# A change to a kernel

A Trainium2 kernel in raw Bass. Each change is traced through the code before it is run; then its result is given, and at the end why.

## The inputs

From the reference program:

~~~python
kernel_name = 'mk_gnn_preln_d4_gnn_r8_7b6047'
~~~

The reference program's inputs, by name, type and shape:

~~~text
x: float32 [6250, 128]
src: int32 [200000]
dst: int32 [200000]
edge_attr_20: float32 [200000, 20]
edge_type_64: int32 [200000]
edge_weight1: float32 [200000, 1]
L0_gnn_W1: float32 [128, 128]
L0_gnn_b1: float32 [128]
L0_gnn_W2: float32 [128, 128]
L0_gnn_b2: float32 [128]
L1_gnn_W_in: float32 [128, 128]
L1_gnn_W_f1: float32 [20, 128]
L1_gnn_b_f1: float32 [128]
L1_gnn_W_f2: float32 [128, 128]
L1_gnn_b_f2: float32 [128]
L1_gnn_W_o1: float32 [128, 128]
L1_gnn_b_o1: float32 [128]
L1_gnn_W_o2: float32 [128, 128]
L1_gnn_b_o2: float32 [128]
L2_gnn_Wl: float32 [128, 128]
L2_gnn_bl: float32 [128]
L2_gnn_Wr: float32 [128, 128]
L2_gnn_br: float32 [128]
L2_gnn_We: float32 [1, 128]
L2_gnn_att: float32 [128]
L2_gnn_bias_out: float32 [128]
L2_gnn_bn_gamma: float32 [128]
L2_gnn_bn_beta: float32 [128]
L3_gnn_rel_embed_weight: float32 [64, 128]
L3_gnn_W: float32 [128, 128]
~~~

## The kernel

This version passes the check below. Parts that the changes do not touch are left out, as marked.

~~~python
from contextlib import ExitStack
import concourse.bass as bass
from concourse import mybir
F32 = mybir.dt.float32
BF16 = mybir.dt.bfloat16
I32 = mybir.dt.int32
ALU = mybir.AluOpType
ACT = mybir.ActivationFunctionType
AX = mybir.AxisListType.X
P = 128
NODES = 6250
D = 128
EDGES = 200000
# ... lines 14 to 16 left out
WIN = (NODES + P - 1) // P
# ... lines 18 to 20 left out
GE = KG * P
U = 4
NG = (EDGES // GE + 1 + WIN + U - 1) // U * U
# ... lines 24 to 37 left out
NL = NG + 2 * U
GP = NL // KG
class Since:
# ... lines 41 to 44 left out
    def passed(self, n, *sems):
        for sem in sems:
            self.counts[sem.name] = self(sem) + n
def flat(ap):
    return ap.rearrange("p a b -> p (a b)")
def program(nc, x, src, dst, attr, etype, weight, W1, b1, W2, b2, W_in, W_f1, b_f1, W_f2, b_f2,
            W_o1, b_o1, W_o2, b_o2, Wl, bl, Wr, br, We, att, bias_out, bn_g, bn_b, rel, WT3, out):
    since = Since()
# ... lines 53 to 61 left out
    with top:
# ... lines 63 to 139 left out
        k.nc, k.since, k.link, k.chain, k.linked, k.sem, k.sb, k.pb = nc, since, link, chain, linked, sem, sb, pb
# ... lines 141 to 157 left out
        k.stage = {n: sem(n) for n in (
            "staged", "turned", "turned_sb", "multiplied", "epilogued", "bulk_act", "bulk_pe",
            "rel_ready", "onehot_ready", "onehot_turned", "onehotT_ready", "summed", "added", "row_used",
            "attr_turned", "attrT_ready", "hidden_ready", "soft1", "soft2", "soft3", "soft4", "soft_ready",
            "filter_ready", "far_ready", "biased", "message_ready", "index_ready", "meta_ready",
            "edge_term", "in1", "in2", "in3", "product", "scores", "diagonal", "spread", "group_max",
            "new_max", "part1", "part2", "part3", "part4", "max_ready", "shrink_in", "shrink", "max_kept",
            "own_max", "below", "clipped", "expd", "prob_ready")}
# ... lines 166 to 204 left out
def pack_edges(k):
    nc, link, sem, sb = k.nc, k.link, k.sem, k.sb
    with ExitStack() as own:
# ... lines 208 to 211 left out
        at = sb(own, "at", [P, 2, JC * RBF])
# ... lines 213 to 290 left out
        for o in range(2):
# ... lines 292 to 323 left out
            k.since.passed(NCH, hot_ready, hot_used)
# ... lines 325 to 359 left out
                    link(dve, nc.vector.tensor_tensor(past[:, :, :], gi[:, :].unsqueeze(2).to_broadcast([GP, KG, WIN]),
                                                      upto[0:GP, 0:WIN].unsqueeze(1).to_broadcast([GP, KG, WIN]), ALU.is_ge))
                    link(dve, nc.vector.tensor_reduce(gw[o][:, :], past[:, :, :], AX, ALU.add))
                    link(dve, nc.vector.scalar_tensor_tensor(groups[:, 0:WIN], groups[:, 0:WIN], -float(GE),
                                                             count[o][:, 0:WIN], ALU.mult, ALU.add))
                    link(dve, nc.vector.tensor_tensor(took[:, :, :], past[:, :, :],
                                                      groups[0:GP, 0:WIN].unsqueeze(1).to_broadcast([GP, KG, WIN]), ALU.mult))
                    link(dve, nc.vector.tensor_reduce(gs[o][:, :], took[:, :, :], AX, ALU.add))
                    link(dve, nc.vector.scalar_tensor_tensor(gs[o][:, :], gi[:, :], float(GE), gs[o][:, :], ALU.mult, ALU.add))
                    link(dve, nc.vector.tensor_scalar(gs[o][:, :], gs[o][:, :], float(EDGES), None, ALU.min))
                    link(dve, nc.vector.tensor_copy(gs_i[o][:, :], gs[o][:, :]))
                    link(dve, nc.vector.tensor_copy(gw_i[o][:, :], gw[o][:, :]))
                    link(dve, nc.vector.tensor_scalar(gb[o][:, :], gw[o][:, :], float(P), None, ALU.mult))
                nc.vector.tensor_copy(run[:, :], first[1][:, :]).then_inc(listed, 1)
            @block.sync
            def _(sp):
                sp.wait_ge(listed, 1)
                for o in range(2):
                    for i, t in enumerate((gw_i[o], gs_i[o])):
                        sp.dma_start(k.lists[o, i, :].rearrange("(p q) -> p q", p=GP), t[:, :]).then_inc(list_out, 16)
                    sp.dma_start(k.bases[o, :].rearrange("(p q) -> p q", p=GP), gb[o][:, :]).then_inc(list_out, 16)
                sp.wait_ge(list_out, 96)
                for o in range(2):
                    sp.dma_start(k.glist[o][:, :, :], k.lists[o, :, :].rearrange("(a i) g -> a i g", a=1)).then_inc(list_in, 16)
                    sp.dma_start(k.gbase[o][:, :], k.bases[o:o + 1, :].broadcast_to([P, NL])).then_inc(list_in, 16)
                sp.wait_ge(list_in, 64)
        pos = sb(own, "pos", [P, J])
        pos_i = sb(own, "pos_i", [P, J], I32)
        place = sb(own, "place", [P, T, WP])
        ranked, placed, based, own_place = (sem(n) for n in ("ranked", "placed", "based", "own_place"))
        pos_ready, pos_out = sem("pos_ready"), sem("pos_out")
        with nc.Block() as block:
            @block.vector
# ... lines 393 to 401 stand in the diff
                    dve.wait_ge(placed, c + 1)
                    nc.vector.tensor_tensor(run[:, :], run[:, :], k.psum[1][:, 0:WP], ALU.add).then_inc(based, 1)
                    nc.vector.tensor_tensor(place[:, :, :], place[:, :, :], hot[:, 0, :, :], ALU.mult).then_inc(own_place, 1)
                    dve.wait_ge(own_place, 2 * c + 1)
                    nc.vector.tensor_reduce(pos[:, cols(c)], place[:, :, :], AX, ALU.add).then_inc(own_place, 1)
                    dve.wait_ge(own_place, 2 * c + 2)
                    one_hot(1, cols(c + 1), 0).then_inc(hot_ready, 1)
                dve.wait_ge(hot_ready, h0 + NCH + 1)
                nc.vector.tensor_copy(pos_i[:, :], pos[:, :]).then_inc(pos_ready, 1)
            @block.tensor
            def _(pe):
# ... lines 413 to 419 stand in the diff
                        n = T - 1 - t
                        nc.tensor.matmul(k.psum[0][:, (t + 1) * WP:T * WP].rearrange("p (t w) -> p t w", w=WP),
                                         k.ones_b[:, :], hot[:, 0, t:t + 1, :].to_broadcast([P, n, WP]),
                                         start=False, stop=t == T - 2)
                    for t in range(T):
                        last = nc.tensor.matmul(k.psum[1][:, 0:WP], k.ones_b[:, :], hot[:, 0, t, :],
                                                start=t == 0, stop=t == T - 1)
                    last.then_inc(ranked, 1)
            @block.sync
            def _(sp):
                sp.wait_ge(pos_ready, 1)
                sp.dma_start(k.epos.rearrange("(p j) a -> p (j a)", p=P), pos_i[:, :]).then_inc(pos_out, 16)
                sp.wait_ge(pos_out, 16)
        k.since.passed(NCH + 1, hot_ready)
def load_nodes(k):
    nc, link, xs = k.nc, k.link, k.xs
    zeroed, x_in = k.sem("zeroed"), k.sem("x_in")
    k.valid = k.sb(k.top, "valid", [P, 1])
    valid_i = k.sb(k.top, "valid_i", [P, 1], I32)
    with nc.Block() as block:
        @block.vector
        def _(dve):
            nc.vector.memset(xs[:, WIN - 1, :], 0.0).then_inc(zeroed, 1)
            dve.wait_ge(x_in, 1)
            link(dve, nc.vector.tensor_copy(k.valid[:, :], valid_i[:, :]))
            link(dve, nc.vector.tensor_scalar(k.valid[:, :], k.valid[:, :], float(LAST), None, ALU.is_lt))
            link(dve, nc.vector.memset(k.near[:, WIN, :], 0.0))
        @block.gpsimd
        def _(pool):
            pool.iota(valid_i[:, :], pattern=[[0, 1]], base=0, channel_multiplier=1).then_inc(x_in, 1)
        @block.sync
        def _(sp):
            sp.wait_ge(zeroed, 1)
# ... lines 453 to 456 left out
def layernorm_relu(k):
# ... lines 458 to 480 left out
    k.since.passed(2, by_act)
def split_near(k, t):
    nc = k.nc
    with nc.Block() as block:
        @block.vector
        def _(dve):
            parts = [k.near[:, 0:WIN, i * D:(i + 1) * D] for i in range(3)]
            split3(nc, lambda ins: k.link(dve, ins), *parts, t[:, :, :], k.acc[:, 0:WIN, 0:D])
def publish(k, t, split):
    nc = k.nc
    if split:
        split_near(k, t)
    out = k.stored
    b = k.since(out)
    with nc.Block() as block:
        @block.sync
        def _(sp):
            if split:
                sp.dma_start(k.table3.rearrange("(w p) c -> p w c", p=P), k.near[:, :, :]).then_inc(out, 16)
                sp.wait_ge(out, b + 16)
            else:
                sp.dma_start(k.table[0:WIN * P, :].rearrange("(w p) c -> p w c", p=P), t[:, :, :]).then_inc(out, 16)
                sp.dma_start(k.table[WIN * P:WP * P, :], k.ones[:, :]).then_inc(out, 16)
                sp.wait_ge(out, b + 32)
    k.since.passed(16 if split else 32, out)
TILES = 7
def node_product(k, W, bias, src, dst, how, add=None):
    assert WIN % TILES == 0
    nc, n = k.nc, TILES * D
    staged, turned, turned_sb, multiplied, epilogued = (k.stage[x] for x in ("staged", "turned", "turned_sb", "multiplied", "epilogued"))
    s, t, ts, m, e = (k.since(x) for x in (staged, turned, turned_sb, multiplied, epilogued))
    all_banks = k.banks[:, :, :].rearrange("p b c -> p (b c)")
    w_sb = k.weights[W][0]
    row = k.rows[bias][0] if bias else None
    turns = WIN // TILES
# ... lines 516 to 525 stand in the diff
                    nc.vector.tensor_tensor(st, src[:, win, 0:D], add[:, win, 0:D], ALU.add).then_inc(staged, 1)
                ps = all_banks[:, 1024:1024 + n].rearrange("p (w d) -> p w d", d=D)
                dve.wait_ge(multiplied, m + i + 1)
                if how == "relu":
                    nc.vector.tensor_scalar(dst[:, win, :], ps, 0.0, None, ALU.max).then_inc(epilogued, 2)
                elif how == "copy":
                    nc.vector.tensor_scalar(dst[:, win, :], ps, 1.0, None, ALU.mult).then_inc(epilogued, 2)
                elif how == "add":
# ... lines 534 to 544 stand in the diff
                pe.wait_ge(staged, s + i + 1)
                for w in range(TILES):
                    last = nc.tensor.transpose(all_banks[:, w * D:(w + 1) * D], k.staging[:, w * D:(w + 1) * D], k.ident[:, :])
                last.then_inc(turned, 1)
                pe.wait_ge(turned_sb, ts + i + 1)
                for w in range(TILES):
                    o = all_banks[:, 1024 + w * D:1024 + (w + 1) * D]
                    last = nc.tensor.matmul(o, k.staging_t[:, w * D:(w + 1) * D], w_sb[:, :], start=True, stop=row is None)
                    if row is not None:
                        last = nc.tensor.matmul(o, k.ones[0:1, :], row[:, :], start=False, stop=True)
                last.then_inc(multiplied, 1)
        @block.scalar
        def _(act):
            with act.Fori(0, turns) as i:
# ... lines 559 to 565 stand in the diff
    nc, link, hs = k.nc, k.link, k.hs
    soft = k.acc[:, 0:WIN, 0:D]
    by_act = k.stage["bulk_act"]
    b = k.since(by_act)
    with nc.Block() as block:
        @block.scalar
        def _(act):
            nc.scalar.activation(soft, hs[:, :, :], ACT.Abs).then_inc(by_act, 1)
            act.wait_ge(by_act, b + 1)
            nc.scalar.activation(soft, soft, ACT.Exp, scale=-1.0).then_inc(by_act, 1)
            act.wait_ge(by_act, b + 2)
            nc.scalar.activation(soft, soft, ACT.Ln, bias=1.0).then_inc(by_act, 1)
        @block.vector
        def _(dve):
            dve.wait_ge(by_act, b + 3)
            link(dve, nc.vector.tensor_scalar(hs[:, :, :], hs[:, :, :], 0.0, -LOG2, ALU.max, ALU.add))
            link(dve, nc.vector.tensor_tensor(hs[:, :, :], hs[:, :, :], soft, ALU.add))
    k.since.passed(3, by_act)
def skewed(eng, *stages):
    most = max(lead for lead, _ in stages)
    for n in range(-most, 0):
        for lead, stage in stages:
            if n + lead >= 0:
                stage(0, n + lead)
    with eng.Fori(0, NG, U) as g:
        for u in range(U):
            for lead, stage in stages:
                stage(g, u + lead)
def landed(g, ahead, each=16):
    return g * (each // U) + (ahead // U + 1) * each
def per_slot(since, sems, each, lead):
    for u, sem in enumerate(sems):
        since.passed(each * (NG // U + (u < lead)), sem)
def window(eng, k, o, g):
# ... lines 600 to 602 left out
def segment_sums(k, o):
    nc, st = k.nc, k.stage
    rel_ready, onehot_ready, summed, added = (st[x] for x in ("rel_ready", "onehot_ready", "summed", "added"))
    width, key = (RW, C_DST) if o == 0 else (MW, M_SRC)
    records = k.erec if o == 0 else k.mrec
    s_rel, s_hot, s_sum, s_add = (k.since(x) for x in (rel_ready, onehot_ready, summed, added))
    s_row, s_pool = [k.since(x) for x in k.rows_in], [k.since(x) for x in k.pool_done]
    lead = 1
    with ExitStack() as own:
# ... lines 612 to 615 left out
        with nc.Block() as block:
# ... lines 617 to 625 left out
            if o == 0:
                @block.gpsimd
                def _(pool):
                    def gather(g, a):
                        pool.wait_ge(k.rows_in[a], s_row[a] + landed(g, a))
                        pool.wait_ge(summed, s_sum + g + a + 1)
                        pool.sem_inc(k.begun, 1)
# ... lines 633 to 639 left out
            def _(dve):
                nc.vector.memset(k.acc[:, :, :], 0.0).then_inc(added, 2)
# ... lines 642 to 651 left out
                def add(g, a):
                    w = window(dve, k, o, g + a)
                    dve.wait_ge(summed, s_sum + U + g + a + 1)
                    dve.wait_ge(added, s_add + 2 + g + a)
                    nc.vector.tensor_tensor(k.acc[:, w, 0:D], k.psum[a % 2][:, 0:D].unsqueeze(1), k.acc[:, w, 0:D],
                                            ALU.add).then_inc(added, 1)
                skewed(dve, (lead, one_hot), (0, add))
            @block.tensor
            def _(pe):
                pe.sem_inc(summed, U)
                def total(g, a):
                    pe.wait_ge(onehot_ready, s_hot + g + a + 1)
                    pe.wait_ge(added, s_add + g + a + 1)
# ... lines 665 to 673 left out
    k.since.passed(NG + lead, rel_ready, onehot_ready)
    k.since.passed(NG + U, summed)
    k.since.passed(NG + 2, added)
# ... lines 677 to 679 left out
def filter_messages(k):
    nc, st = k.nc, k.stage
    names = ("rel_ready", "onehot_ready", "onehot_turned", "onehotT_ready", "attr_turned", "attrT_ready", "hidden_ready",
             "soft1", "soft2", "soft3", "soft4", "soft_ready", "filter_ready", "far_ready", "biased", "index_ready",
             "message_ready")
    (rel_ready, onehot_ready, onehot_turned, onehotT_ready, attr_turned, attrT_ready, hidden_ready, soft1, soft2, soft3,
     soft4, soft_ready, filter_ready, far_ready, biased, index_ready, message_ready) = (st[x] for x in names)
    at = {st[x].name: k.since(st[x]) for x in names}
# ... lines 688 to 690 left out
    with ExitStack() as own:
# ... lines 692 to 703 left out
        padded = k.sem("padded")
        with nc.Block() as block:
            @block.sync
            def _(sp):
                sp.wait_ge(padded, 2)
                sp.dma_start(k.mrec[EDGES:EP, :].rearrange("(p j) c -> p j c", j=8), pad[:, :, :]).then_inc(padded, 16)
                def load(g, a):
                    u = a % U
                    sp.wait_ge(message_ready, at[message_ready.name] + g + a + 1)
                    e0 = first_edge(sp, k, 0, g + a)
                    sp.dma_start(rows[:, u, :, :].rearrange("p q c -> p (q c)"),
                                 k.erec[bass.ds(e0, GE), :].rearrange("(p q) c -> p (q c)", q=KG)).then_inc(k.rows_in[u], 16)
                    sp.dma_start(pos[:, u, :], k.epos[bass.ds(e0, GE), :].rearrange("(p q) c -> p (q c)", q=KG))\
                        .then_inc(k.rows_in[u], 16)
                skewed(sp, (2, load))
                sp.wait_ge(padded, 18)
            @block.gpsimd
            def _(pool):
                def scatter(g, a):
                    pool.wait_ge(message_ready, at[message_ready.name] + U + g + a + 1)
                    pool.sem_inc(k.begun, 1)
                    for q in range(KG):
                        pool.indirect_dma_start(
                            k.mrec[:, :], bass.IndirectOffsetOnAxis(ap=index[:, a, q:q + 1], axis=0), msg[:, a, q, :], None,
                            bounds_check=EDGES - 1, oob_is_err=False).then_inc(k.pool_done[a], 16)
                skewed(pool, (0, scatter))
                for u in range(U):
                    pool.wait_ge(k.pool_done[u], s_pool[u] + 16 * KG * NG // U)
            @block.vector
            def _(dve):
                nc.vector.memset(pad[:, :, :], 0.0).then_inc(padded, 1)
                dve.wait_ge(padded, 1)
                nc.vector.memset(pad_i[:, :, M_SRC:M_SRC + 1], NOWHERE).then_inc(padded, 1)
# ... lines 737 to 742 stand in the diff
                    nc.vector.tensor_scalar(rel[:, u, :], rows[:, u, :, C_DST].bitcast(I32), k.gbase[0][:, bass.ds(g + a, 1)],
                                            None, ALU.subtract).then_inc(rel_ready, 1)
                    dve.wait_ge(rel_ready, at[rel_ready.name] + g + a + 1)
                    for q in range(KG):
                        last = nc.vector.tensor_scalar(hot[:, u, q, :], k.iota_b[:, :], rel[:, u, q:q + 1], None, ALU.is_equal)
                    last.then_inc(onehot_ready, 1)
                def softplus(g, a):
                    b = a % 2
                    dve.wait_ge(soft1, at[soft1.name] + g + a + 1)
                    nc.vector.tensor_scalar(sp_t[:, b, :], hidden_ps[b], k.bf1[:, :], 0.0, ALU.add, ALU.max).then_inc(soft4, 1)
                    dve.wait_ge(soft4, at[soft4.name] + g + a + 1)
                    dve.wait_ge(soft3, at[soft3.name] + g + a + 1)
                    nc.vector.scalar_tensor_tensor(sp_t[:, b, :], sp_t[:, b, :], -LOG2, soft[:, b, :], ALU.add, ALU.add)\
# ... lines 756 to 764 stand in the diff
                    dve.wait_ge(filter_ready, at[filter_ready.name] + g + a + 1)
                    dve.wait_ge(message_ready, at[message_ready.name] + U + g + a)
                    nc.vector.tensor_tensor(tmp[:, :, :], filter_ps[b].rearrange("p (q d) -> p q d", d=D),
                                            b_f2[:, :].unsqueeze(1).to_broadcast([P, KG, D]), ALU.add).then_inc(biased, 1)
                    dve.wait_ge(biased, at[biased.name] + g + a + 1)
                    dve.wait_ge(far_ready, at[far_ready.name] + g + a + 1)
                    for q in range(KG):
                        last = nc.vector.scalar_tensor_tensor(msg[:, u, q, 0:D], tmp[:, q, :], rows[:, u, q, C_WT:C_WT + 1],
                                                              far_ps[b][:, q * D:(q + 1) * D], ALU.mult, ALU.mult)
                    last.then_inc(message_ready, 1)
                skewed(dve, (2, one_hot), (1, softplus), (0, message))
            @block.scalar
            def _(act):
                act.sem_inc(onehotT_ready, 1)
                act.sem_inc(attrT_ready, 1)
                def turn(g, a):
                    u, b = a % U, a % 2
                    act.wait_ge(onehot_turned, at[onehot_turned.name] + g + a + 1)
                    nc.scalar.activation(hot_t[:, u, :], hot_ps, ACT.Copy).then_inc(onehotT_ready, 1)
                    act.wait_ge(attr_turned, at[attr_turned.name] + g + a + 1)
                    nc.scalar.activation(attr_t[:, b, :], attr_ps, ACT.Copy).then_inc(attrT_ready, 1)
                    act.wait_ge(hidden_ready, at[hidden_ready.name] + g + a + 1)
                    nc.scalar.activation(soft[:, b, :], hidden_ps[b], ACT.Abs, bias=k.bf1[:, :]).then_inc(soft1, 1)
                    act.wait_ge(soft1, at[soft1.name] + g + a + 1)
                    nc.scalar.activation(soft[:, b, :], soft[:, b, :], ACT.Exp, scale=-1.0).then_inc(soft2, 1)
                    act.wait_ge(soft2, at[soft2.name] + g + a + 1)
                    nc.scalar.activation(soft[:, b, :], soft[:, b, :], ACT.Ln, bias=1.0).then_inc(soft3, 1)
                skewed(act, (2, turn))
            @block.tensor
            def _(pe):
                def turn(g, a):
                    u = a % U
                    pe.wait_ge(onehot_ready, at[onehot_ready.name] + g + a + 1)
                    pe.wait_ge(onehotT_ready, at[onehotT_ready.name] + g + a + 1)
                    for q in range(KG):
                        last = nc.tensor.transpose(hot_ps[:, q * P:(q + 1) * P], hot[:, u, q, :], k.ident_b[:, :])
                    last.then_inc(onehot_turned, 1)
                    pe.wait_ge(attrT_ready, at[attrT_ready.name] + g + a + 1)
                    for q in range(KG):
                        last = nc.tensor.transpose(attr_ps[:, q * P:(q + 1) * P], rows[:, u, q, 0:RBF], k.ident[:, :])
                    last.then_inc(attr_turned, 1)
                def filters(g, a):
                    b = a % 2
                    pe.wait_ge(soft_ready, at[soft_ready.name] + 2 + g + a + 1)
                    pe.wait_ge(message_ready, at[message_ready.name] + U - 1 + g + a)
                    for q in range(KG):
                        last = nc.tensor.matmul(filter_ps[b][:, q * D:(q + 1) * D], sp_t[:, b, q * P:(q + 1) * P], w_f2[:, :],
                                                start=True, stop=True)
                    last.then_inc(filter_ready, 1)
                    near_rows(pe, k, 0, g + a, far_ps[b], hot_t[:, a % U, :], onehotT_ready, at[onehotT_ready.name] + 1 + g + a + 1)\
                        .then_inc(far_ready, 1)
                def hidden(g, a):
                    b = a % 2
                    pe.wait_ge(attrT_ready, at[attrT_ready.name] + 1 + g + a + 1)
                    pe.wait_ge(soft_ready, at[soft_ready.name] + g + a + 1)
                    nc.tensor.matmul(hidden_ps[b], k.w_f1[:, :], attr_t[:, b, :], start=True, stop=True).then_inc(hidden_ready, 1)
                skewed(pe, (2, turn), (1, filters), (2, hidden))
    since = k.since
    since.passed(NG + 2, rel_ready, onehot_ready, onehot_turned, attr_turned, hidden_ready, soft1, soft2, soft3)
# ... lines 824 to 830 stand in the diff
def near_rows(pe, k, o, g, ps, hot_t, ready, value, stop=True):
    nc = k.nc
    w = window(pe, k, o, g)
    pe.wait_ge(ready, value)
    for q in range(KG):
        for part in range(3):
            last = nc.tensor.matmul(ps[:, q * D:(q + 1) * D], hot_t[:, q * P:(q + 1) * P], k.near[:, w, part * D:(part + 1) * D]
                                    .rearrange("p a d -> p (a d)"), start=part == 0, stop=stop and part == 2)
    return last
def attention(k, layer):
    nc, st, o = k.nc, k.stage, layer
    names = ("rel_ready", "onehot_ready", "onehot_turned", "onehotT_ready", "edge_term", "far_ready", "in1", "in2", "in3",
             "product", "scores", "diagonal", "spread", "group_max", "new_max", "shrink_in", "part1", "part2", "part3", "part4",
             "max_ready", "max_kept", "shrink", "own_max", "below", "clipped", "expd", "prob_ready", "summed", "added")
    (rel_ready, onehot_ready, onehot_turned, onehotT_ready, edge_term, near_ready, in1, in2, in3, product, scores, diagonal,
     spread, group_max, new_max, shrink_in, part1, part2, part3, part4, max_ready, max_kept, shrink, own_max, below, clipped,
     expd, prob_ready, summed, added) = (st[x] for x in names)
    base = {st[x].name: k.since(st[x]) for x in names}
    s_row, s_pool = [k.since(x) for x in k.rows_in], [k.since(x) for x in k.pool_done]
    at = lambda sem, n: base[sem.name] + n
    width, key, other = (RW, C_DST, C_SRC) if o == 0 else (MW, M_SRC, M_DST)
    records = k.erec if o == 0 else k.mrec
    HW = P if o == 0 else P + NTYPE
    We, att = k.wide["We"][0], k.wide["att"][0]
    XW = D + 4
    with ExitStack() as own:
        sb = lambda name, shape, dt=F32: k.sb(own, f"{name}{o}", shape, dt)
        rows, rel = sb("a_rows", [P, U, KG, width]), sb("a_rel", [P, U, KG])
        kind = sb("a_kind", [P, U, KG])
        hot, hot_t = sb("a_hot", [P, 2, KG, HW], BF16), sb("a_hot_t", [P, U, GE], BF16)
        not_t = sb("a_not_t", [P, U, GE], BF16)
        kind_t = sb("a_kind_t", [NTYPE, 2, GE], BF16) if o else None
        far = sb("a_far", [P, U, KG, XW])
# ... lines 864 to 866 left out
        gmax, nmax = sb("a_gmax", [P, 1]), sb("a_nmax", [P, 1])
        rest, parts = sb("a_rest", [P, 2]), sb("a_parts", [P, 2, 4], BF16)
        fall, factor = sb("a_fall", [P, 2]), sb("a_factor", [P, 2])
        under, ex = sb("a_under", [P, 2, KG]), sb("a_ex", [P, 2, KG])
        prob = sb("a_prob", [P, 2, KG, P])
        hot_ps = k.psum[0].bitcast(BF16)
        near_ps, spread_ps, own_ps, sum_ps = k.psum[1:3], k.psum[3], k.psum[4], k.psum[5:7]
        with nc.Block() as block:
            @block.sync
            def _(sp):
                def load(g, a):
                    sp.wait_ge(summed, at(summed, g + a + 1))
                    e0 = first_edge(sp, k, o, g + a)
                    sp.dma_start(rows[:, a % U, :, :].rearrange("p q c -> p (q c)"),
                                 records[bass.ds(e0, GE), :].rearrange("(p q) c -> p (q c)", q=KG)).then_inc(k.rows_in[a % U], 16)
                skewed(sp, (3, load))
            @block.gpsimd
            def _(pool):
                def gather(g, a):
                    u = a % U
                    pool.wait_ge(k.rows_in[u], s_row[u] + landed(g, a))
                    pool.wait_ge(summed, at(summed, g + a + 1))
                    pool.sem_inc(k.begun, 1)
                    for q in range(KG):
                        pool.indirect_dma_start(
                            far[:, u, q, 0:D], None, k.table[:, :],
                            bass.IndirectOffsetOnAxis(ap=rows[:, u, q, other:other + 1].bitcast(I32), axis=0))\
                            .then_inc(k.pool_done[u], 16)
                skewed(pool, (2, gather))
            @block.vector
            def _(dve):
                nc.vector.memset(k.acc[:, :, :], 0.0)
                nc.vector.memset(far[:, :, :, :], 1.0)
# ... lines 900 to 905 stand in the diff
                    u, b = a % U, a % 2
                    dve.wait_ge(k.rows_in[u], s_row[u] + landed(g, a))
                    nc.vector.tensor_scalar(rel[:, u, :], rows[:, u, :, key].bitcast(I32), k.gbase[o][:, bass.ds(g + a, 1)],
                                            None, ALU.subtract).then_inc(rel_ready, 1)
                    if o:
                        nc.vector.tensor_copy(kind[:, u, :], rows[:, u, :, M_TYPE].bitcast(I32)).then_inc(rel_ready, 1)
                    dve.wait_ge(rel_ready, at(rel_ready, (1 + o) * (g + a + 1)))
                    dve.wait_ge(onehot_turned, at(onehot_turned, g + a + 1))
                    for q in range(KG):
                        last = nc.vector.tensor_scalar(hot[:, b, q, 0:P], k.iota_b[:, :], rel[:, u, q:q + 1], None, ALU.is_equal)
                        if o:
                            last = nc.vector.tensor_scalar(hot[:, b, q, P:HW], k.iota_b[:, 0:NTYPE], kind[:, u, q:q + 1], None,
                                                           ALU.is_equal)
                    last.then_inc(onehot_ready, 1)
# ... lines 920 to 926 stand in the diff
                        nc.vector.tensor_tensor(work[:, :, :], near_ps[b].rearrange("p (q d) -> p q d", d=D), far[:, u, :, 0:D],
                                                ALU.add).then_inc(in1, 1)
                        dve.wait_ge(in1, at(in1, g + a + 1))
                        dve.wait_ge(edge_term, at(edge_term, g + a + 1))
                        nc.vector.tensor_tensor(work[:, :, :], work[:, :, :], term[:, b, :, :], ALU.add).then_inc(in2, 1)
                        dve.wait_ge(in2, at(in2, g + a + 1))
                        nc.vector.scalar_tensor_tensor(work[:, :, :], work[:, :, :], 0.2, work[:, :, :], ALU.mult, ALU.max)\
                            .then_inc(in3, 1)
                        dve.wait_ge(in3, at(in3, g + a + 1))
                        nc.vector.tensor_tensor(work[:, :, :], work[:, :, :], att[:, :].unsqueeze(1).to_broadcast([P, KG, D]),
                                                ALU.mult).then_inc(product, 1)
                    else:
                        dve.wait_ge(edge_term, at(edge_term, g + a + 1))
                        nc.vector.tensor_tensor(work[:, :, :], term[:, b, :, :], far[:, u, :, 0:D], ALU.mult).then_inc(product, 1)
                    dve.wait_ge(product, at(product, g + a + 1))
                    nc.vector.tensor_reduce(score[:, u, :], work[:, :, :], AX, ALU.add).then_inc(scores, 1)
                def node_max(g, a):
# ... lines 944 to 950 stand in the diff
                    dve.wait_ge(new_max, at(new_max, n + 1))
                    nc.vector.tensor_tensor(fall[:, b:b + 1], k.top_score[:, w], nmax[:, :], ALU.subtract).then_inc(shrink_in, 1)
                    nc.vector.tensor_copy(parts[:, b, 0:1], nmax[:, :]).then_inc(part1, 1)
                    dve.wait_ge(part1, at(part1, n + 1))
                    nc.vector.tensor_tensor(rest[:, 0:1], nmax[:, :], parts[:, b, 0:1], ALU.subtract).then_inc(part2, 1)
                    dve.wait_ge(part2, at(part2, n + 1))
                    nc.vector.tensor_copy(parts[:, b, 1:2], rest[:, 0:1]).then_inc(part3, 1)
                    dve.wait_ge(part3, at(part3, n + 1))
                    nc.vector.tensor_tensor(parts[:, b, 2:3], rest[:, 0:1], parts[:, b, 1:2], ALU.subtract).then_inc(max_ready, 1)
                    nc.vector.tensor_scalar(k.top_score[:, w], nmax[:, :], 1.0, None, ALU.mult).then_inc(max_kept, 1)
                def under_max(g, a):
                    u, b, n = a % U, a % 2, g + a
                    dve.wait_ge(own_max, at(own_max, n + 1))
                    dve.wait_ge(scores, at(scores, 2 + n + 1))
                    nc.vector.scalar_tensor_tensor(under[:, b, :], own_ps[:, 0:KG], -1.0, score[:, u, :], ALU.mult, ALU.add)\
                        .then_inc(below, 1)
                    dve.wait_ge(below, at(below, 1 + n + 1))
                    nc.vector.tensor_scalar(under[:, b, :], under[:, b, :], 0.0, None, ALU.min).then_inc(clipped, 1)
                def probabilities(g, a):
                    u, b, n = a % U, a % 2, g + a
                    dve.wait_ge(expd, at(expd, n + 1))
                    for q in range(KG):
                        last = nc.vector.tensor_scalar(prob[:, b, q, :], k.iota_b[:, :], rel[:, u, q:q + 1], ex[:, b, q:q + 1],
                                                       ALU.is_equal, ALU.mult)
                    last.then_inc(prob_ready, 1)
                def add(g, a):
                    b, n = a % 2, g + a
                    w = window(dve, k, o, n)
                    dve.wait_ge(summed, at(summed, U + n + 1))
                    dve.wait_ge(shrink, at(shrink, n + 1))
                    dve.wait_ge(added, at(added, 2 + n))
                    nc.vector.scalar_tensor_tensor(k.acc[:, w, 0:D + 1], k.acc[:, w, 0:D + 1], factor[:, b:b + 1],
                                                   sum_ps[b][:, 0:D + 1].unsqueeze(1), ALU.mult, ALU.add).then_inc(added, 1)
                skewed(dve, (0, under_max), (3, one_hot), (0, probabilities), (1, node_max), (2, score_edges), (0, add))
            @block.scalar
            def _(act):
                act.sem_inc(onehotT_ready, 1)
# ... lines 988 to 1008 left out
                def shrinks(g, a):
                    b, n = a % 2, g + a
                    act.wait_ge(shrink_in, at(shrink_in, n + 1))
                    nc.scalar.activation(factor[:, b:b + 1], fall[:, b:b + 1], ACT.Exp).then_inc(shrink, 1)
                def diagonals(g, a):
# ... lines 1014 to 1017 left out
                    last.then_inc(diagonal, 1)
                skewed(act, (0, exps), (3, turn), (1, shrinks), (2, diagonals))
            @block.tensor
            def _(pe):
                pe.sem_inc(onehot_turned, 2)
                def spreads(g, a):
                    u, b, n = a % U, a % 2, g + a
                    pe.wait_ge(diagonal, at(diagonal, n + 1))
                    pe.wait_ge(group_max, at(group_max, n + 1))
                    nc.tensor.matmul(spread_ps, k.ones[:, :], diag[:, b, :, :].rearrange("p q n -> p (q n)"), start=True, stop=False)
                    nc.tensor.matmul(spread_ps, k.floor_b[:, :], not_t[:, u, :], start=False, stop=True).then_inc(spread, 1)
# ... lines 1029 to 1038 left out
                def sums(g, a):
                    u, b, n = a % U, a % 2, g + a
                    pe.wait_ge(prob_ready, at(prob_ready, n + 1))
                    pe.wait_ge(added, at(added, n + 1))
                    for q in range(KG):
                        last = nc.tensor.matmul(sum_ps[b][:, 0:D + 1], prob[:, b, q, :], far[:, u, q, 0:D + 1],
                                                start=q == 0, stop=q == KG - 1)
                    last.then_inc(summed, 1)
                def rows_near(g, a):
                    u, b, n = a % U, a % 2, g + a
                    pe.wait_ge(scores, at(scores, n + 1))
                    if o == 0:
                        near_rows(pe, k, o, n, near_ps[b], hot_t[:, u, :], onehotT_ready, at(onehotT_ready, 1 + n + 1))\
                            .then_inc(near_ready, 1)
                        return
                    w = window(pe, k, o, n)
                    pe.wait_ge(onehotT_ready, at(onehotT_ready, 1 + n + 1))
                    for q in range(KG):
                        cols = slice(q * P, (q + 1) * P)
                        for part in range(3):
                            nc.tensor.matmul(near_ps[b][:, cols], hot_t[:, u, cols], k.near[:, w, part * D:(part + 1) * D]
                                             .rearrange("p a d -> p (a d)"), start=part == 0, stop=False)
                        for part in range(3):
                            last = nc.tensor.matmul(near_ps[b][:, cols], kind_t[:, b, cols], k.rel3[:, part * D:(part + 1) * D],
                                                    start=False, stop=part == 2)
                    last.then_inc(near_ready, 1)
                def own_maxima(g, a):
                    u, b, n = a % U, a % 2, g + a
                    pe.wait_ge(max_ready, at(max_ready, n + 1))
                    pe.wait_ge(below, at(below, n + 1))
                    for q in range(KG):
                        for part in range(3):
                            last = nc.tensor.matmul(own_ps[:, q:q + 1], hot_t[:, u, q * P:(q + 1) * P], parts[:, b, part:part + 1],
                                                    start=part == 0, stop=part == 2)
                    last.then_inc(own_max, 1)
                skewed(pe, (1, spreads), (3, turn), (0, sums), (3, rows_near), (1, own_maxima))
    since = k.since
    since.passed((NG + 3) * (1 + o), rel_ready)
    since.passed(NG + 3, onehot_ready, near_ready, edge_term)
    since.passed(NG + 5, onehot_turned)
# ... lines 1079 to 1086 stand in the diff
    per_slot(since, k.pool_done, 16 * KG, 2)
def gat_output(k):
    nc, link, hs, acc, stat = k.nc, k.link, k.hs, k.acc, k.stat
    by_act, by_pe = k.stage["bulk_act"], k.stage["bulk_pe"]
    b, p = k.since(by_act), k.since(by_pe)
    full = [P, WIN, D]
    spread = lambda t: t.unsqueeze(1).to_broadcast(full)
    with ExitStack() as own:
        part, mean = k.sb(own, "bn_part", [P, D]), k.sb(own, "bn_mean", [P, D])
        scale = k.sb(own, "bn_scale", [P, D])
        with nc.Block() as block:
            @block.vector
            def _(dve):
                link(dve, nc.vector.tensor_scalar(stat[0][:, :], acc[:, 0:WIN, D], 1e-16, None, ALU.add))
                link(dve, nc.vector.reciprocal(stat[0][:, :], stat[0][:, :]))
                link(dve, nc.vector.tensor_tensor(acc[:, 0:WIN, 0:D], acc[:, 0:WIN, 0:D], stat[0][:, :].unsqueeze(2).to_broadcast(full), ALU.mult))
                link(dve, nc.vector.tensor_tensor(hs[:, :, :], hs[:, :, :], acc[:, 0:WIN, 0:D], ALU.add))
                nc.vector.tensor_tensor(hs[:, :, :], hs[:, :, :], spread(k.wide["bias_out"][0][:, :]), ALU.add).then_inc(by_act, 1)
                dve.wait_ge(by_act, b + 2)
                for i, t in enumerate((hs[:, :, :], acc[:, 0:WIN, 0:D])):
                    if i:
                        link(dve, nc.vector.tensor_tensor(t, hs[:, :, :], hs[:, :, :], ALU.mult))
                    link(dve, nc.vector.tensor_scalar(t[:, WIN - 1, :], t[:, WIN - 1, :], k.valid[:, :], None, ALU.mult))
                    nc.vector.tensor_reduce(part[:, :], t.rearrange("p w d -> p d w"), AX, ALU.add).then_inc(by_pe, 1)
                    dve.wait_ge(by_pe, p + 2 * i + 2)
                    if i == 0:
                        link(dve, nc.vector.tensor_scalar(mean[:, :], k.psum[0][:, 0:D], 1.0 / NODES, None, ALU.mult))
                        link(dve, nc.vector.tensor_tensor(hs[:, :, :], hs[:, :, :], spread(mean[:, :]), ALU.subtract))
                    else:
                        nc.vector.tensor_scalar(scale[:, :], k.psum[0][:, 0:D], 1.0 / NODES, 1e-5, ALU.mult, ALU.add).then_inc(by_act, 1)
                dve.wait_ge(by_act, b + 4)
                link(dve, nc.vector.reciprocal(scale[:, :], scale[:, :]))
                link(dve, nc.vector.tensor_tensor(scale[:, :], scale[:, :], k.wide["bn_g"][0][:, :], ALU.mult))
                link(dve, nc.vector.tensor_tensor(hs[:, :, :], hs[:, :, :], spread(scale[:, :]), ALU.mult))
                link(dve, nc.vector.tensor_tensor(hs[:, :, :], hs[:, :, :], spread(k.wide["bn_b"][0][:, :]), ALU.add))
# ... lines 1122 to 1133 left out
    k.since.passed(4, by_act, by_pe)
def relation_output(k):
# ... lines 1136 to 1168 left out
    k.since.passed(2, by_act)
    k.since.passed(4, by_pe)
def store_nodes(k):
# ... lines 1172 to 1179 left out
    k.since.passed(32, out)
# ... lines 1181 to 1199 left out
~~~

## The check

Each version is built for the chip and then run in the instruction-level simulator with its race detector on. The run must end, and the outputs must be finite and agree with the reference within bounds. A version can fail by a data race, a semaphore race, a deadlock, NaN or inf, wrong values, a read of memory that it has not written, or a refusal by the build. The simulator fills memory that was never written with NaN and refuses most reads of bytes that still belong to an earlier tile.

## Change 1, to the kernel above

~~~diff
--- before.py
+++ after.py
@@ -393,9 +393,10 @@
             def _(dve):
                 h0 = k.since(hot_ready)
                 one_hot(1, cols(0), 0).then_inc(hot_ready, 1)
+                dve.sem_inc(based, 1)
                 with dve.Fori(0, NCH) as c:
                     dve.wait_ge(ranked, c + 1)
-                    dve.wait_ge(based, c)
+                    dve.wait_ge(based, c + 1)
                     dve.wait_ge(hot_ready, h0 + c + 1)
                     nc.vector.tensor_tensor(place[:, :, :], k.psum[0][:, 0:T * WP].rearrange("p (t w) -> p t w", w=WP),
                                             run[:, :].unsqueeze(1).to_broadcast([P, T, WP]), ALU.add).then_inc(placed, 1)
@@ -413,7 +414,7 @@
                 h0 = k.since(hot_ready)
                 with pe.Fori(0, NCH) as c:
                     pe.wait_ge(hot_ready, h0 + c + 1)
-                    pe.wait_ge(based, c)
+                    pe.wait_ge(based, c + 1)
                     f = hot[:, 0, :, :].rearrange("p t w -> p (t w)")
                     nc.tensor.matmul(k.psum[0][:, 0:T * WP], k.before_b[:, :], f, start=True, stop=False)
                     for t in range(T - 1):
@@ -516,10 +517,11 @@
     with nc.Block() as block:
         @block.vector
         def _(dve):
+            dve.sem_inc(epilogued, 1)
             with dve.Fori(0, turns) as i:
                 win = bass.ds(i * TILES, TILES)
                 st = k.staging[:, :].rearrange("p (w d) -> p w d", d=D)
-                dve.wait_ge(epilogued, e + i * 2)
+                dve.wait_ge(epilogued, e + 1 + i * 2)
                 if add is None:
                     nc.vector.tensor_scalar(st, src[:, win, 0:D], 1.0, None, ALU.mult).then_inc(staged, 1)
                 else:
@@ -534,11 +536,11 @@
                     nc.vector.tensor_tensor(dst[:, win, :], ps, dst[:, win, :], ALU.add).then_inc(epilogued, 2)
                 else:
                     nc.vector.tensor_scalar(st, ps, 0.2, None, ALU.mult).then_inc(epilogued, 1)
-                    dve.wait_ge(epilogued, e + i * 2 + 1)
+                    dve.wait_ge(epilogued, e + i * 2 + 2)
                     nc.vector.tensor_tensor(st, st, ps, ALU.max).then_inc(k.stage["bulk_pe"], 1)
                     dve.wait_ge(k.stage["bulk_pe"], k.since(k.stage["bulk_pe"]) + i + 1)
                     nc.vector.tensor_tensor(dst[:, win, :], st, dst[:, win, :], ALU.add).then_inc(epilogued, 1)
-            dve.wait_ge(epilogued, e + 2 * turns)
+            dve.wait_ge(epilogued, e + 1 + 2 * turns)
         @block.tensor
         def _(pe):
             with pe.Fori(0, turns) as i:
@@ -559,7 +561,7 @@
                 act.wait_ge(turned, t + i + 1)
                 nc.scalar.activation(k.staging_t[:, :], all_banks[:, 0:n], ACT.Copy).then_inc(turned_sb, 1)
     k.since.passed(turns, staged, turned, turned_sb, multiplied)
-    k.since.passed(2 * turns, epilogued)
+    k.since.passed(2 * turns + 1, epilogued)
     if how == "leaky":
         k.since.passed(turns, k.stage["bulk_pe"])
 def shifted_softplus(k):
@@ -737,6 +739,7 @@
                 nc.vector.memset(msg[:, :, :, :], 0.0).then_inc(message_ready, U)
                 dve.wait_ge(message_ready, at[message_ready.name] + U)
                 dve.sem_inc(soft_ready, 2)
+                dve.sem_inc(index_ready, 1)
                 def one_hot(g, a):
                     u = a % U
                     dve.wait_ge(k.rows_in[u], s_row[u] + landed(g, a, 32))
@@ -756,9 +759,9 @@
                         .then_inc(soft_ready, 1)
                 def message(g, a):
                     u, b = a % U, a % 2
-                    dve.wait_ge(index_ready, at[index_ready.name] + 2 * (g + a))
+                    dve.wait_ge(index_ready, at[index_ready.name] + 1 + 2 * (g + a))
                     nc.vector.tensor_scalar(off[:, :], rel[:, u, :], float(P), FAR, ALU.is_ge, ALU.mult).then_inc(index_ready, 1)
-                    dve.wait_ge(index_ready, at[index_ready.name] + 2 * (g + a) + 1)
+                    dve.wait_ge(index_ready, at[index_ready.name] + 2 * (g + a) + 2)
                     dve.wait_ge(k.pool_done[u], s_pool[u] + landed(g, a, 16 * KG) - 16 * KG)
                     nc.vector.tensor_tensor(index[:, u, :], off[:, :], pos[:, u, :], ALU.add).then_inc(index_ready, 1)
                     nc.vector.tensor_copy(msg[:, u, :, M_SRC:M_SRC + 3].bitcast(I32), rows[:, u, :, C_SRC:C_SRC + 3].bitcast(I32))
@@ -824,7 +827,7 @@
     since.passed(NG + 3, onehotT_ready, attrT_ready, soft_ready)
     since.passed(NG + 1, soft4, filter_ready, far_ready)
     since.passed(NG, biased)
-    since.passed(2 * NG, index_ready)
+    since.passed(2 * NG + 1, index_ready)
     since.passed(NG + U, message_ready)
     per_slot(since, k.rows_in, 32, 2)
     per_slot(since, k.pool_done, 16 * KG, 0)
@@ -900,6 +903,7 @@
                 nc.vector.memset(k.top_score[:, :], -BIG).then_inc(added, 2)
                 dve.wait_ge(added, at(added, 2))
                 dve.sem_inc(summed, U)
+                dve.sem_inc(max_kept, 1)
                 for s, c in ((scores, 2), (group_max, 1), (below, 1)):
                     dve.sem_inc(s, c)
                 def one_hot(g, a):
@@ -920,7 +924,6 @@
                 def score_edges(g, a):
                     u, b = a % U, a % 2
                     dve.wait_ge(k.pool_done[u], s_pool[u] + landed(g, a, 16 * KG))
-                    dve.wait_ge(product, at(product, g + a))
                     dve.wait_ge(scores, at(scores, 2 + g + a))
                     if o == 0:
                         dve.wait_ge(near_ready, at(near_ready, g + a + 1))
@@ -944,7 +947,7 @@
                     b, n = a % 2, g + a
                     w = window(dve, k, o, n)
                     dve.wait_ge(spread, at(spread, n + 1))
-                    dve.wait_ge(max_kept, at(max_kept, n))
+                    dve.wait_ge(max_kept, at(max_kept, 1 + n))
                     nc.vector.tensor_reduce(gmax[:, :], spread_ps, AX, ALU.max).then_inc(group_max, 1)
                     dve.wait_ge(group_max, at(group_max, 1 + n + 1))
                     nc.vector.tensor_tensor(nmax[:, :], gmax[:, :], k.top_score[:, w], ALU.max).then_inc(new_max, 1)
@@ -1079,8 +1082,8 @@
     since.passed(NG + 4, onehotT_ready, scores)
     if o == 0:
         since.passed(NG + 2, in1, in2, in3)
-    since.passed(NG + 2, product, diagonal, group_max, added)
-    since.passed(NG + 1, spread, new_max, shrink_in, part1, part2, part3, max_ready, max_kept, shrink, own_max, below)
+    since.passed(NG + 2, product, diagonal, group_max, added, max_kept)
+    since.passed(NG + 1, spread, new_max, shrink_in, part1, part2, part3, max_ready, shrink, own_max, below)
     since.passed(NG, clipped, expd, prob_ready)
     since.passed(NG + U, summed)
     per_slot(since, k.rows_in, 16, 3)
~~~

### Trace

Step 1. The diff, hunk by hunk.
- pack_edges vector: adds `dve.sem_inc(based, 1)`; the loop wait on `based` goes from c to c + 1. Buffers concerned: `run`, `place`, psum[0], psum[1].
- pack_edges tensor: its wait on `based` goes from c to c + 1.
- node_product vector: adds `dve.sem_inc(epilogued, 1)`; the loop-head wait becomes e + 1 + 2i.
- node_product leaky branch and tail: waits become e + 2i + 2 and e + 1 + 2·turns.
- node_product bookkeeping: `passed(2 * turns + 1, epilogued)`.
- filter_messages: adds `dve.sem_inc(index_ready, 1)`; the waits become 1 + 2n and 2n + 2; bookkeeping becomes 2·NG + 1.
- attention: adds `dve.sem_inc(max_kept, 1)`; node_max waits for 1 + n; `max_kept` is booked as NG + 2.
- attention score_edges: removes `dve.wait_ge(product, at(product, g + a))`. Buffer: `work`.

Step 2. `based`. Can a wait go one step early or late? The vector queue gives 1 before its loop, then one per trip on the `run` update that reads psum[1].
- c = 0: PE waits for 1, met by the added increment. DVE cannot reach its own increment before `ranked` >= 1, which PE gives after its matmuls, so nothing else can satisfy that wait.
- c = 1: both wait for 2, which needs the trip-0 `run` update.
- Middle, c = 10: 11 = 1 + 10 updates.
- Last, c = NCH − 1: NCH = 1 + (NCH − 1).

PE cannot overwrite psum[0] early either. The update that raises `based` stands behind `dve.wait_ge(placed, c + 1)`, and `placed` comes with completion of the psum[0] read. The new increment stands after the first one_hot on the vector queue, and PE also waits for `hot_ready`, so there is no cycle. `based` is used with absolute values here, both before and after the change, and no `passed` call names it; both printed users are moved.

Step 3. `epilogued`. turns = 49 / 7 = 7.
- relu, copy, add: start e; after the increment e + 1. Trip 0 waits for e + 1 and leaves e + 3; trip 3 waits for e + 7 = 1 + 3·2; trip 6 waits for e + 13 and leaves e + 15. The tail waits for e + 1 + 14 = e + 15.
- leaky: trip 0 starts at e + 1; the 0.2 product raises it to e + 2; the wait is e + 0 + 2. The final add raises it to e + 3, which trip 1 waits for. Trip 6: 13, 14, 15; the middle wait is 12 + 2 = 14.

Would the early part of a leaky trip be let through without the scaled value having landed? The value before it is e + 2i + 1 and the wait is e + 2i + 2, so the completion is required. PE waits only for `staged` and `turned_sb`, and ACT only for `turned`, so no printed reader of `epilogued` keeps an old value. The booked amount is 15, equal to the real total, so the next call's e is right. The tail wait means that all earlier increments have arrived before another call adds its own.

Step 4. Staging in node_product. DVE rewrites `k.staging` on trip i. PE's transposes of trip i − 1 read it, but DVE waited for `multiplied` of that trip before the epilogue, and the new loop-head wait demands that epilogue. The order is kept.

Step 5. `index_ready`. NG = 440 if KG = 4 (KG's line is left out); the formula works for any NG. The message stage has lead 0, so it runs NG times.
- n = 0: waits for 1 (the increment), `off` raises to 2, waits for 2, `index` raises to 3.
- n = 1: waits for 3, then 4, leaving 5.
- n = 200: waits for 401 = 1 + 400, then 402.
- Last, n = NG − 1: waits for 2·NG − 1, then 2·NG, leaving 2·NG + 1, as booked.

Could `off` be overwritten while `index` of the previous group still reads it? The wait 1 + 2n includes that instruction's increment. GpSimd's scatter waits for `message_ready`, not `index_ready`, so it has no shifted value to miss.

Step 6. `max_kept`. node_max has lead 1: one prologue call at n = 0, then n = 1..NG, so NG + 1 increments. With the initial one that is NG + 2, matching the moved bookkeeping, and the name is gone from the NG + 1 line, so it is not counted twice.
- n = 0: waits for base + 1, met by the increment.
- n = 1: waits for base + 2, which needs the `top_score` write of n = 0.
- n = NG: waits for base + NG + 1 = 1 + NG.

In the second attention layer the base is NG + 2 higher. Could that layer's `sem_inc` stand in for the last, never locally awaited `max_kept` of the previous layer? The first wait is base + 1, and reaching it takes every earlier increment plus the new one, so a late one only delays it. `top_score` at n is then read only after its previous write completed. Lines 988 to 1008, 1014 to 1017 and 1029 to 1038 are left out; no printed wait outside node_max uses `max_kept`.

Step 7. The removed `product` wait. Does score_edges now overwrite `work` while the last group still uses it? The trip before ended with `dve.wait_ge(product, at(product, g + a + 1))` on the same vector queue, then a reduce giving `scores`. At trip n the remaining wait is `scores` >= 2 + n; DVE gives 2 at the start, and n reduces supply the rest.
- n = 0: no earlier user of `work`; the old wait was for base, trivially met.
- n = 1: `scores` >= 3 needs reduce 0, which was issued only after DVE had waited for `product` >= 1.
- n = NG + 1: `scores` >= NG + 3 needs reduce NG, issued after `product` >= NG + 1.

So the removed wait demanded a value that DVE had already seen. For o = 0 and o = 1 alike the next writer of `work` stands behind the `scores` wait, which also covers the reduce's read. The multiply's write of the older group is covered by its own wait, so no reliance on engine order is needed. This matters, since the Trainium skill's VectorE page says that the per-instruction DRAIN does not make a same-engine read-after-write safe. The `product` total is still NG + 2.

Step 8. Deadlock by placement. In attention the new increment stands after `dve.wait_ge(added, at(added, 2))`, which only the memset on that queue has to satisfy; nobody printed needs `max_kept` sooner. In filter_messages the increment stands after the `message_ready` wait for U, given by DVE's own memset. In node_product it comes first. None of the four waits on something behind itself.

Step 9. Legality. `sem_inc` on the vector queue is a form this kernel already uses (`dve.sem_inc(soft_ready, 2)`). No tensor, shape, bank or space changes.

Step 10. Weighing. Every shifted wait has one matching initial increment and matching bookkeeping, and no fault was found. The riskiest access is the overwrite of `work` after the removed wait, closed by `dve.wait_ge(scores, at(scores, 2 + g + a))` together with the earlier `product` wait on the same queue. A small risk remains in a left-out user of `max_kept`. The forecast is that the version passes.

Verdict before the run: it passes the check (chance of passing: 95 in 100).

### Result

The version passed the check.

## Why change 1 passed

A near version deadlocked:

~~~text
DeadlockException: Deadlock detected!
simulate(): machine quiescent with 30 timeline(s) still parked — deadlock:
  core 0 I-5152: parked on SemWait { wait: SyncWait { sync_type: semaphore, id: 177, ant_name: Some("rows_in0"), wait_mode: sem_ge_reg, wait_value: None, wait_reg: Some("Pool_tmp_5148") }, receive_overhead_ns: 8 }
  core 0 I-5287: parked on SemWait { wait: SyncWait { sync_type: semaphore, id: 172, ant_name: Some("own_max"), wait_mode: sem_ge_reg, wait_value: None, wait_reg: Some("DVE_tmp_5283") }, receive_overhead_ns: 11 }
[cut]
~~~

From that version to this one:

~~~diff
--- before.py
+++ after.py
@@ -1085,5 +1085,4 @@
     since.passed(NG + 2, product, diagonal, group_max, added, max_kept)
     since.passed(NG + 1, spread, new_max, shrink_in, part1, part2, part3, max_ready, shrink, own_max, below)
-    since.passed(1, below)
     since.passed(NG, clipped, expd, prob_ready)
     since.passed(NG + U, summed)
~~~

The easiest break is a total booked in `since` that differs from the real increments, because the next `attention` call takes its bases from it. This edit splits `max_kept` off to NG + 2 and leaves `below` at NG + 1. Both are exact: `max_kept` gets 1 from `dve.sem_inc(max_kept, 1)` and NG + 1 from `node_max` at lead 1; `below` gets 1 from the `sem_inc` loop and NG from `under_max` at lead 0.

The near version adds `since.passed(1, below)`, so it books NG + 2 for `below`. In the next layer the semaphore really holds NG + 1, and the initial increment makes NG + 2. PE's `pe.wait_ge(below, at(below, n + 1))` at n = 0 then asks for NG + 3. The only further increment is in `under_max`, behind `dve.wait_ge(own_max, at(own_max, n + 1))`, and `own_max` is given only after PE's wait. That is a cycle.

The message shows a DVE register wait parked on `own_max`, which fits; the PE wait is not shown and would lie in the cut part. The Pool wait on `rows_in0` is likely a consequence. That this is the second layer is likely, since the message gives no layer. The rule comes from the code: the booked total must equal the increments made.

The dropped `product` wait is covered by the later wait for the same value at the end of the preceding `score_edges`.

On a chip. No chip run of this version is shown, and a pass in the simulator leaves that open.

The trace in hindsight. The forecast was right. Step 6 decided it, by counting `max_kept` to NG + 2 and matching the booking; Step 7 soundly closed the removed `product` wait. Recounted: 15 for `epilogued`, 2·NG + 1 for `index_ready`, NG + 2 for `max_kept` and NG = 440 at KG = 4 all hold. A gap: `below`, which stands on the edited line, was never totalled; it is 1 + NG, as booked. KG's value and a possible unseen user of `max_kept` rested on left-out lines; the passing run settles the latter doubt for the simulator only.

To carry over. When a change starts a semaphore with an extra increment or edits its `passed` line, total initial increments plus calls per lead times the increments per call for each name on that line, and compare with the amount booked for the next layer.
